# A change to a kernel

A Trainium2 kernel in raw Bass. Each change is traced through the code before it is run; then its result is given, and at the end why.

## The inputs

From the reference program:

~~~python
kernel_name = 'mk_gnn_resnorm_d4_gnn_r8_202e2d'
~~~

The reference program's inputs, by name, type and shape:

~~~text
x: float32 [256, 768]
src: int32 [4096]
dst: int32 [4096]
edge_type_3: int32 [4096]
L0_gnn_query_embs: float32 [8, 64, 768]
L0_gnn_W_rel1: float32 [3, 768, 768]
L0_gnn_W_root1: float32 [768, 768]
L0_gnn_b1: float32 [768]
L0_gnn_W_rel2: float32 [3, 768, 768]
L0_gnn_W_root2: float32 [768, 768]
L0_gnn_b2: float32 [768]
L0_gnn_Wg: float32 [768, 1536]
L0_gnn_bg: float32 [768]
L0_gnn_Wq: float32 [768, 1536]
L0_gnn_bq: float32 [768]
L1_gnn_W1: float32 [768, 768]
L1_gnn_b1: float32 [768]
L1_gnn_W2: float32 [768, 768]
L1_gnn_b2: float32 [768]
L2_gnn_W: float32 [768, 768]
L2_gnn_b: float32 [768]
L3_gnn_W1: float32 [3, 768, 768]
L3_gnn_q1: float32 [768, 4]
L3_gnn_k1: float32 [768, 4]
L3_gnn_b1: float32 [768]
L3_gnn_W2: float32 [3, 768, 768]
L3_gnn_q2: float32 [768, 1]
L3_gnn_k2: float32 [768, 1]
L3_gnn_b2: float32 [768]
~~~

## The kernel

This version passes the check below. Parts that the changes do not touch are left out, as marked.

~~~python
from contextlib import ExitStack
import concourse.bass as bass
from concourse import mybir
P = 128
N = 256
NM = N // P
F = 768
FC = F // P
FH = F // 2
E = 4096
EC = E // P
R = 3
B = 8
NB = N // B
L = 64
LH = 32
NJ = 4
JS = NB // NJ
STEPS = B * JS
HEADS = (4, 1)
BANKS = 8
RING = 7
HOT = 4
ATT = 4
LAG = 3
CHUNKS = (slice(0, 512), slice(512, 2 * F))
REDS = STEPS + LAG
BIG = 1e30
EPS = 1e-5
EPS_Z = 1e-16
SLOPE = 0.2
ALU = mybir.AluOpType
ACT = mybir.ActivationFunctionType
AX = mybir.AxisListType
# ... lines 35 to 39 left out
WEIGHTS = ["WgT_q"]
GATE_AT = []
# ... lines 42 to 48 left out
BY_POOL = [WEIGHTS.index(_n) for _n in ("WgT_q", "W1_1", "W2_0")]
def plan_tiles():
# ... lines 51 to 71 left out
    t += [(("out", 1, m, h), "V") for m in range(NM) for h in range(2)]
    t += [(("xT", 1, c), "S") for c in range(FC)]
    t += [(("Yg", 2, m, h), "S") for m in range(NM) for h in range(2)]
    t += [(("out", 2, m, h), "V") for m in range(NM) for h in range(2)]
    t += [(("xT", 2, c), "S") for c in range(FC)]
    for k in range(2):
        t += [(("KT", k), "A"), (("QN", k), "A")]
        t += [(("Kb", k, i), "V") for i in range((HEADS[k] * R + 1) // 2)]
        t += [(("Yr", k, r, m, h), "A") for r in range(R) for m in range(NM) for h in range(2)]
        t += [(("PT", k, m, h, s), "AV"[s]) for m in range(NM) for h in range(HEADS[k]) for s in range(NM)]
        if k == 0:
            t += [(("att", m, h), "V") for m in range(NM) for h in range(2)]
            t += [(("hT", c), "S") for c in range(FC)]
        else:
            t += [(("out", 3, m, h), "V") for m in range(NM) for h in range(2)]
    return t
TILES = plan_tiles()
NUMBER = {name: i for i, (name, _) in enumerate(TILES)}
KIND = dict(TILES)
DRAINS = {name: sum((e == "A") == (KIND[name] == "A") for _, e in TILES[:i + 1]) for name, i in NUMBER.items()}
HIGHS = {name: sum(e == "S" for _, e in TILES[:i + 1]) for name, i in NUMBER.items()}
def build(nc, a, out):
    ctx = ExitStack()
    with ctx:
        def sem(name):
            return ctx.enter_context(nc.semaphore(name))
        def sb(name, shape, dt=F32, stack=ctx):
            return stack.enter_context(nc.sbuf_tensor(name, shape, dt))
# ... lines 100 to 103 left out
        HA = sb("colsA", [P, 2, FC, N], F32R)
        HB = sb("colsB", [P, 2, FC, N], F32R)
        QX = sb("qi_cols", [P, 2, FC, N], F32R)
        TY = sb("y_rows", [P, NM, F])
# ... lines 108 to 111 left out
        ident = sb("ident", [P, P])
        sel = sb("gate_select", [P, JS, P], F32R)
# ... lines 114 to 119 left out
        QN = sb("q_of_node", [P, NM, R * 2 * HEADS[0]])
        KT = window[0:R * 2 * HEADS[0], :]
# ... lines 122 to 148 left out
        with ExitStack() as stage:
            sb("moving_stays_1", [P, B, 2, F], F32R, stage)
            Y = sb("products", [P, 2, NM, R, F], F32R, stage)
        with ExitStack() as stage:
            U = sb("edge_scores", [P, NM, HEADS[0], R, N], F32, stage)
            PT = sb("edge_weights_T", [P, NM, HEADS[0], R, N], F32, stage)
            Yf = sb("rgat_products", [P, NM, R, F], F32, stage)
            xplus = sb("x_plus_bias", [P, NM, F], F32, stage)
            brow = sb("bias_rows", [P, 2, F], F32, stage)
            xrows = sb("x_rows", [P, NM, F], F32, stage)
        with ExitStack() as stage:
            Yg = sb("gcn_products", [P, 2, 2, NM, F], F32R, stage)
        def flat(t):
            return t[:, :, :].rearrange("p c n -> p (c n)")
        hot = [hot_rows[:, i, :] for i in range(HOT)]
        qT = [t[:, :, :, :].rearrange("p a c n -> p (a c n)").rearrange("p (c l) -> p c l", c=FC) for t in (HA, QX)]
        hg = HB[:, :, :, :].rearrange("p a c n -> p a (c n)").rearrange("p a (m f) -> p a m f", m=NM)
        alpha = att[:, 0, :, :].rearrange("p h f -> p (h f)").rearrange("p (c n) -> p c n", c=FC)
        thT = att[:, 1, :, :].rearrange("p h f -> p (h f)").rearrange("p (c n) -> p c n", c=FC)
        wq_rows = [TY[:, 0, :], TY[:, 1, :], att[:, 0, 1, :]]
        yrows = TY
        hide = AnT[:, 0]
        elu_m = U[:, 0, 0:2, :, :].rearrange("p h r n -> p (h r n)").rearrange("p (m f) -> p m f", m=NM)
        att_flat = [att[:, i, :, :].rearrange("p h f -> p (h f)") for i in range(ATT)]
        qrep_flat = [qrep[:, u, :, :].rearrange("p h f -> p (h f)") for u in range(2)]
        Mt_graph = Mt[:, :, :, :].rearrange("p b h f -> p b (h f)")
        ps = ctx.enter_context(nc.psum_tensor("ps", [P, BANKS, 512], F32))
        gsum = [ps[:, 3 * i:3 * i + 3, :].rearrange("p b n -> p (b n)") for i in range(2)]
        gqi = [ps[:, 6 + h, 0:FH] for h in range(2)]
        def psum(name, width, parts=P):
            return ps[0:parts, NUMBER[name] % BANKS, 0:width]
        tile_full = sem("tile_full")
        drained = {"A": sem("drained_by_act"), "V": sem("drained_by_dve")}
# ... lines 182 to 186 left out
        tile_high = sem("tile_high")
# ... lines 188 to 193 left out
        sel_made = sem("sel_made")
# ... lines 195 to 219 left out
        AFTER = {"h0": 0, "gate0": FC, "h1": 2 * FC, "gcn": 3 * FC}
# ... lines 221 to 224 left out
        dve_chain = sem("dve_chain")
        var_ready = sem("var_ready")
        std_ready = sem("std_ready")
        x_ready = sem("x_ready")
        brow_in = sem("brow_in")
        xplus_ready = sem("xplus_ready")
        u_ready = sem("u_ready")
        nmax_ready = sem("nmax_ready")
        e_ready = sem("e_ready")
        p_ready = sem("p_ready")
        elu_min = sem("elu_min")
        elu_exp = sem("elu_exp")
        elu_rows = sem("elu_rows")
        bias1_in = sem("bias1_in")
        out_done = sem("out_done")
        block = ctx.enter_context(nc.Block())
        def wait_drained(eng, *names):
            most = {}
            for name in names:
                e = "A" if KIND[name] == "A" else "V"
                most[e] = max(most.get(e, 0), DRAINS[name])
            for e, n in most.items():
                eng.wait_ge(drained[e], n)
        def wait_split(eng, n):
            i = (n - 1) // FC
            same = sum((k in BY_POOL) == (i in BY_POOL) for k in range(i))
            eng.wait_ge(low_by_pool if i in BY_POOL else low_by_dve, same * FC + (n - 1) % FC + 1)
        def wait_full(eng, name):
            eng.wait_ge(tile_full, NUMBER[name] + 1)
        def place_hg(queue, m):
            for q in range(B // NM):
                b = m * (B // NM) + q
                for part in range(2):
                    rows = hg[q * NB:(q + 1) * NB, part, m, :].bitcast(F32)
                    queue.dma_start(Mt[(2 + part) * LH:(3 + part) * LH, b, :, :].bitcast(F32),
                                    rows.unsqueeze(1).broadcast_to([NB, 2, F])).then_inc(hg_in[b], 16)
        @block.sync
        def _(sp):
            for k, name in enumerate(("dst", "src", "etype")):
                sp.dma_start(idx[:, k, :], a[name].rearrange("(p c) -> p c", p=P)).then_inc(ints_in, 16)
            loaded = [0]
            def load_until(i, chunk=0):
                while loaded[0] < min(i * FC + chunk, len(WEIGHTS) * FC):
                    j = loaded[0]
                    if j >= RING:
                        sp.wait_ge(chunks_used, j - RING + 1)
                    w = a[WEIGHTS[j // FC]].rearrange("(c p) n -> p c n", p=P)
                    sp.dma_start(raw[:, j % RING, :], w[:, j % FC, :]).then_inc(raw_in[j % RING], 16)
                    loaded[0] += 1
            qT_rows = a["qT"].rearrange("(c p) n -> p c n", p=P)
            sp.dma_start(q_raw[:, :, :], qT_rows).then_inc(q_in, 16)
            load_until(1, 1)
            sp.dma_start(x_raw[:, :, :], a["xT"].rearrange("(c p) n -> p c n", p=P)).then_inc(x_in, 16)
            sp.dma_start(bg_raw[:, :], a["bg"]).then_inc(small_in, 16)
            sp.dma_start(bcol[:, :, :], a["bias_cols"]).then_inc(small_in, 16)
            for k in range(2):
                sp.dma_start(qk[k][:, :, :], a[f"qk{k}"]).then_inc(small_in, 16)
            q_rows = a["q"].rearrange("(b h l) f -> b l h f", h=2, l=LH)
            def place_q(g, b, u):
                for n in range(NJ):
                    sp.dma_start(qrep[n * LH:(n + 1) * LH, u, :, :],
                                 q_rows[bass.ds(b, 1), :, :, :].rearrange("o l h f -> (o l) h f")).then_inc(
                        qrep_in[u], 16)
            for g in range(2):
                load_until(GATE_AT[g] - 1, 1)
                wait_drained(sp, ("agg", g, FC - 1))
                for u in range(2):
                    place_q(g, u, u)
                load_until(GATE_AT[g], 1)
                for m in range(NM):
                    wait_drained(sp, ("hg", g, m, 1))
                    place_hg(sp, m)
                load_until(GATE_AT[g] + 1, 1)
                with sp.Fori(1, B // 2) as i2:
                    for u in range(2):
                        sp.wait_ge(prod_ready, i2 * (4 * JS) + (4 + 2 * (STEPS * g + JS * (u - 1))))
                        place_q(g, i2 * 2 + u, u)
            sp.wait_ge(prods_summed, 2 * REDS)
            sp.dma_start(xrows[:, :, :], a["x"].rearrange("(m p) f -> p m f", p=P)).then_inc(x_rows_in, 16)
            for k in range(2):
                sp.dma_start(brow[:, k, :], a[f"brow{k}"].partition_broadcast(P)).then_inc(brow_in, 16)
            load_until(WEIGHTS.index("gcn3"))
            sp.wait_ge(xplus_ready, 1)
            sp.dma_start(brow[:, 0, :], a["brow2"].partition_broadcast(P)).then_inc(brow_in, 16)
            load_until(WEIGHTS.index("W1_0"), 1)
            sp.wait_ge(xplus_ready, 2)
            sp.dma_start(brow[:, 1, :], a["brow3"].partition_broadcast(P)).then_inc(bias1_in, 16)
            load_until(len(WEIGHTS))
            for m in range(NM):
                sp.wait_ge(x_ready, 2 * (NM * 3 + m + 1))
                sp.dma_start(out[m * P:(m + 1) * P, :], xrows[:, m, :]).then_inc(out_done, 16)
            sp.wait_ge(out_done, 16 * NM)
        @block.gpsimd
        def _(pool):
            pool.iota(iota_i[:, :], [[1, F]], base=0, channel_multiplier=0).then_inc(iota_made, 1)
            pool.memset(ident[:, :], 0.0).then_inc(const_made, 1)
            pool.memset(window[:, :], 0.0).then_inc(const_made, 1)
            pool.wait_ge(const_made, 2)
# ... lines 323 to 336 left out
            def split_weight(i):
                for c in range(FC):
                    j = i * FC + c
                    pool.wait_ge(high_made, j + 1)
                    s = j % RING
                    pool.tensor_tensor(Wl[:, s, :], raw[:, s, :], Wh[:, s, :], ALU.subtract).then_inc(
                        low_by_pool, 1)
                    wait_split(pool, j + 1)
# ... lines 345 to 353 left out
            for part in range(2):
                for b2 in range(2):
                    for h in range(2):
                        p0 = (2 * b2 + h) * LH
                        dst = Mt[part * LH:(part + 1) * LH, b2:B:2, h, :].bitcast(F32)
                        pool.dma_start(dst, qg[p0:p0 + LH, part, :, :].bitcast(F32)).then_inc(qg_placed, 16)
            pool.sem_inc(halves_added, LAG)
            for g in range(2):
# ... lines 362 to 376 left out
            for k in range(3):
                pool.wait_ge(x_ready, 2 * NM * (k + 1))
                pool.wait_ge(brow_in, 16 * (2 if k < 2 else 3))
                for m in range(NM):
                    ins = pool.tensor_tensor(xplus[:, m, :], xrows[:, m, :], brow[:, k % 2, :], ALU.add)
                ins.then_inc(xplus_ready, 1)
            pool.wait_ge(xplus_ready, 3)
            for i in BY_POOL[1:]:
                split_weight(i)
        @block.tensor
        def _(pe):
            weight = [0]
            def product(out, x, y, start, stop):
                pe.matmul(out, x[0], y[0], start=start, stop=False, skip_group_check=True)
                pe.matmul(out, x[0], y[1], start=False, stop=False, skip_group_check=True)
                return pe.matmul(out, x[1], y[0], start=False, stop=stop, skip_group_check=True)
            def parts(t, *at):
                return [t[(slice(None), part) + at] for part in range(2)]
            def acquire(name):
                i = NUMBER[name]
                if i >= BANKS:
                    wait_drained(pe, TILES[i - BANKS][0])
            def stream(name, groups, operands, ready=None, first=True, last=True):
                i = weight[0]
                assert WEIGHTS[i] == name, (WEIGHTS[i], name)
# ... lines 402 to 419 left out
            def rows_product(name, tiles, cols, ready=None, first=True, by_rows=False):
                tiles = [(t, psum(t, FH)) for t in tiles]
                groups = [tiles[:2], tiles[2:]] if by_rows else [tiles]
                stream(name, groups,
                       lambda t, c, w: (cols(c, t[-2]), [p[:, t[-1] * FH:(t[-1] + 1) * FH] for p in w]), ready,
                       first)
            def cols_product(name, tiles, x, ready=None, first=True, last=True, by_tile=False):
                tiles = [(t, psum(t, N)) for t in tiles]
                stream(name, [[t] for t in tiles] if by_tile else [tiles],
                       lambda t, c, w: ([p[:, t[-1] * P:(t[-1] + 1) * P] for p in w], parts(x, c)), ready, first, last)
            def of(t):
                return lambda c, m: parts(t, c, slice(m * P, (m + 1) * P))
            def four(*name):
                return [name + (m, h) for m in range(NM) for h in range(2)]
            def six(*name):
                return [name + (c,) for c in range(FC)]
            def after(what):
                return lambda c: pe.wait_ge(cols_out, AFTER[what] + c + 1)
            def qk_rows(k, r):
                C = 2 * HEADS[k]
# ... lines 440 to 457 left out
            def qk_transposes(k):
                C = 2 * HEADS[k]
                acquire(("wqk", k))
                wait_drained(pe, ("wq", k, R - 1, 0), ("wq", k, R - 1, 1))
                for r in range(R):
                    for c in range(FC):
                        o = c * R * C + r * C
                        mm = pe.matmul(psum(("wqk", k), 512)[:, o:o + C], wq_rows[r][0:2 * C, c * P:(c + 1) * P],
                                       fold[k][:, :], start=True, stop=True)
                mm.then_inc(tile_full, 1)
# ... lines 468 to 483 left out
            def edge_chunk(c, u, first, last):
                pe.wait_ge(hot_ready, c + 1)
                for m in range(NM):
                    for h in range(2):
                        mm = pe.matmul(psum(("A", m, h), FH), hot[u][:, F + m * P:F + (m + 1) * P],
                                       hot[u][:, h * FH:(h + 1) * FH], start=first, stop=last,
                                       skip_group_check=True)
                mm.then_inc(hot_used, 1)
                return mm
# ... lines 493 to 513 left out
            for g in range(2):
# ... lines 515 to 531 left out
                def gate_sum(i, k):
                    if k % JS == 0:
                        pe.wait_ge(hg_placed, i * (B // NM) + (B * g + k // JS + 1))
                    for n in range(3):
                        if n < 2:
                            pe.wait_ge(prod_ready, i * STEPS + (2 * (STEPS * g + k) + 1 + n))
                        mm = pe.matmul(gsum[k % 2][:, n * 512:(n + 1) * 512], sel[:, k % JS, :],
                                       Mt_graph[:, bass.ds(i * (B // NM) + k // JS, 1), n * 512:(n + 1) * 512],
                                       start=True, stop=True)
                        if n != 1:
                            mm.then_inc(sum_ready, 1)
                def gate_reduce(k, added):
                    pe.wait_ge(halves_added, added)
                    z = P - NJ - k * NJ
                    for h in range(2):
                        mm = pe.matmul(gqi[h], window[:, z:z + P], att[:, k % ATT, 0, h * FH:(h + 1) * FH],
                                       start=(k == 0), stop=(k == STEPS // NM - 1), skip_group_check=True)
                    mm.then_inc(prods_summed, 1)
                wait_drained(pe, ("wq", g, R - 1, 0), ("wqk", g))
                pe.wait_ge(sel_made, 4)
                pe.wait_ge(att_clean, g + 1)
                if g == 0:
# ... lines 554 to 569 left out
                cols_product("WqT_h", six("alpha", g), HA, last=False)
                cols_product("WqT_q", six("alpha", g), QX, lambda c: wait_drained(pe, ("qiT", g, c)), first=False,
                             by_tile=(g == 1))
            for h in range(2):
# ... lines 574 to 580 left out
            def to_cols(tiles, rows, ready):
                for m in range(NM):
                    for t in tiles:
                        c = t[-1]
                        if m == 0:
                            acquire(t)
                        if c % (FC // 2) == 0:
                            ready(m, c // (FC // 2))
                        mm = pe.transpose(psum(t, N)[:, m * P:(m + 1) * P], rows[:, m, c * P:(c + 1) * P], ident[:, :])
                        if m == NM - 1:
                            mm.then_inc(tile_full, 1)
            def x_to_cols(k):
                to_cols(six("xT", k), xrows, lambda m, h: pe.wait_ge(x_ready, 2 * (NM * k + m) + h + 1))
            def x_chunk(k):
                return lambda c: wait_drained(pe, ("xT", k, c))
# ... lines 596 to 626 left out
            for k in range(2):
                H, C = HEADS[k], 2 * HEADS[k]
                x = (HB, HA)[k]
                acquire(("KT", k))
                for c in range(FC):
                    wait_drained(pe, ("hT", c) if k else ("xT", 2, c))
                    mm = product(psum(("KT", k), N, R * C), parts(wqk[k], c), parts(x, c), c == 0, c == FC - 1)
                mm.then_inc(tile_full, 1)
                wait_drained(pe, ("KT", k))
                acquire(("QN", k))
                for m in range(NM):
                    mm = pe.transpose(psum(("QN", k), 512)[:, m * R * C:(m + 1) * R * C],
                                      KT[0:R * C, m * P:(m + 1) * P], ident[0:R * C, 0:R * C])
                mm.then_inc(tile_full, 1)
                for i in range((H * R + 1) // 2):
                    acquire(("Kb", k, i))
                    for e in range(2 * i, min(2 * i + 2, H * R)):
                        col = (e % R) * C + H + e // R
                        mm = pe.matmul(psum(("Kb", k, i), 512)[:, (e % 2) * N:(e % 2 + 1) * N],
                                       ident[0:R * C, col:col + 1].broadcast_to([R * C, P]), KT[0:R * C, :],
                                       start=True, stop=True)
                    mm.then_inc(tile_full, 1)
                for r in range(R):
                    rows_product(f"W{k + 1}_{r}", four("Yr", k, r), of(x))
                for m in range(NM):
                    for h in range(H):
                        pe.wait_ge(p_ready, k * NM * HEADS[0] + m * H + h + 1)
                        for s in range(NM):
                            name = ("PT", k, m, h, s)
                            acquire(name)
                            for r in range(R):
                                mm = pe.transpose(psum(name, FH)[:, r * P:(r + 1) * P],
                                                  U[:, m, h, r, s * P:(s + 1) * P], ident[:, :])
                            mm.then_inc(tile_full, 1)
                wait_drained(pe, ("PT", k, NM - 1, H - 1, 0), ("PT", k, NM - 1, H - 1, 1),
                             ("Yr", k, R - 1, NM - 1, 1))
                for m in range(NM):
                    for h in range(2):
                        name = ("att", m, h) if k == 0 else ("out", 3, m, h)
                        acquire(name)
                        D = F // H if k == 0 else FH
                        for e in range(FH // D):
                            head = (2 * h + e) if k == 0 else 0
                            f0 = h * FH + e * D
                            for n in range(R * NM):
                                mm = pe.matmul(psum(name, FH)[:, e * D:(e + 1) * D],
                                               PT[:, n % NM, head, n // NM, m * P:(m + 1) * P],
                                               Yf[:, n % NM, n // NM, f0:f0 + D],
                                               start=(n == 0), stop=(n == R * NM - 1))
                        mm.then_inc(tile_full, 1)
                if k == 0:
                    to_cols([("hT", c) for c in range(FC)], yrows,
                            lambda m, h: pe.wait_ge(elu_rows, m + 1) if h == 0 else None)
        @block.scalar
        def _(act):
            def drain_copy(name, dst, src):
                wait_full(act, name)
                act.activation(dst, src, ACT.Copy).then_inc(drained["A"], 1)
            split = [0, 0]
            def split_to(i, chunk=0):
                for j in range(split[0], min(i * FC + chunk, len(WEIGHTS) * FC)):
                    act.wait_ge(raw_in[j % RING], 16 * (j // RING + 1))
                    act.activation(Wh[:, j % RING, :], raw[:, j % RING, :], ACT.Copy).then_inc(high_made, 1)
                    split[0] = j + 1
            def split_ahead(chunk=FC - 2):
                split[1] += 1
                split_to(split[1], chunk)
            def warm(function):
                act.activation(scratch[:, :], epsc[:, :], function)
            def split_high(name, dst, src):
                wait_full(act, name)
                act.activation(dst, src, ACT.Copy).then_inc(tile_high, 1)
            def four(*name):
                return [name + (m, h) for m in range(NM) for h in range(2)]
            act.wait_ge(q_in, 16)
            for k in range(2):
                c = slice(3 * k, 3 * k + 3)
                act.activation(qT[0][:, c, :], q_raw[:, c, :], ACT.Copy).then_inc(q_high, 1)
            split_to(1)
            act.wait_ge(small_in, 16 * 4)
            act.activation(bg[:, 0, :], bg_raw[:, :], ACT.Copy).then_inc(bg_high, 1)
            act.wait_ge(x_in, 16)
            act.activation(HB[:, 0, :, :], x_raw[:, :, :], ACT.Copy).then_inc(x_high, 1)
            for m in range(NM):
                drain_copy(("A", m, 0), Acnt[:, m, :, :].rearrange("p r n -> p (r n)")[:, 0:FH], psum(("A", m, 0), FH))
# ... lines 712 to 717 left out
            for g in range(2):
                def drain_qk(r):
                    drain_copy(("wq", g, r, 0), wq_rows[r][0:4 * HEADS[g], 0:FH], psum(("wq", g, r, 0), FH, 4 * HEADS[g]))
# ... lines 721 to 737 left out
                    wait_full(act, ("agg", g, c))
                    act.activation(Hf[:, c, :], psum(("agg", g, c), N), ACT.Relu,
                                   bias=bcol[:, g, c:c + 1]).then_inc(drained["A"], 1)
                split_ahead()
                for t in four("hg", g):
                    split_high(t, hg[:, 0, t[-2], t[-1] * FH:(t[-1] + 1) * FH], psum(t, FH))
                split_to(GATE_AT[g])
                drain_qk(R - 1)
                split_high(("wqk", g), wqk[g][:, 0, :, :].rearrange("p c n -> p (c n)"),
                           psum(("wqk", g), FC * R * 2 * HEADS[g]))
                warm(ACT.Sigmoid)
                def sigmoids(first, end):
                    with act.Fori(first // 2, end // 2) as i:
                        for k in range(2):
                            for n in range(2):
                                act.wait_ge(sum_ready, i * 4 + (2 * STEPS * g + 2 * k + n + 1))
                                v = gsum[k][:, CHUNKS[n]]
                                act.activation(v, v, ACT.Sigmoid).then_inc(sig_ready, 1)
                def drain_qi(m):
                    act.wait_ge(prods_summed, REDS * g + LAG + STEPS // NM * (m + 1))
                    for h in range(2):
                        ins = act.activation(yrows[:, m, h * FH:(h + 1) * FH], gqi[h], ACT.Copy)
                    ins.then_inc(qi_rows, 1)
                half = STEPS // NM + LAG + 1
                sigmoids(0, half)
# ... lines 763 to 778 left out
            def layer_norm_std(k):
                warm(ACT.Sqrt)
                for m in range(NM):
                    act.wait_ge(var_ready, NM * k + m + 1)
                    act.activation(mv[:, m, 2:3], mv[:, m, 1:2], ACT.Sqrt, bias=epsc[:, :]).then_inc(std_ready, 1)
            def drain_x(k):
                for c in range(FC):
                    split_high(("xT", k, c), HB[:, 0, c, :], psum(("xT", k, c), N))
            def drain_gcn(k, slot):
                split_to(split[1] + 1)
                for t in four("Yg", k):
                    if t[-2:] == (1, 0):
                        split_ahead(3)
                    split_high(t, Yg[:, 0, slot, t[-2], t[-1] * FH:(t[-1] + 1) * FH], psum(t, FH))
# ... lines 793 to 804 left out
            drain_gcn(2, 0)
            layer_norm_std(2)
            drain_x(2)
            for k in range(2):
                H, C = HEADS[k], 2 * HEADS[k]
                split_to(split[1] + 1)
                drain_copy(("KT", k), KT[0:R * C, :], psum(("KT", k), N, R * C))
                drain_copy(("QN", k), QN[:, :, 0:R * C], psum(("QN", k), NM * R * C).rearrange("p (m c) -> p m c", m=NM))
                wait_drained(act, ("QN", k))
                for i in range((H * R + 1) // 2):
                    wait_full(act, ("Kb", k, i))
                    for e in range(2 * i, min(2 * i + 2, H * R)):
                        h, r = e // R, e % R
                        ins = act.activation(U[:, 0, h, r, :], psum(("Kb", k, i), 512)[:, (e % 2) * N:(e % 2 + 1) * N],
                                             ACT.Identity, bias=QN[:, 0, r * C + h:r * C + h + 1])
                    ins.then_inc(u_ready, 1)
                warm(ACT.Exp)
                def exps(m):
                    act.wait_ge(nmax_ready, NM * k + m + 1)
                    for h in range(H):
                        v = U[:, m, h, :, :].rearrange("p r n -> p (r n)")
                        act.activation(v, v, ACT.Exp, bias=smx[:, m, 1, h:h + 1]).then_inc(e_ready, 1)
                for r in range(R):
                    split_ahead()
                    if r == 0:
                        for m in range(NM):
                            exps(m)
                    for m in range(NM):
                        for h in range(2):
                            drain_copy(("Yr", k, r, m, h), Yf[:, m, r, h * FH:(h + 1) * FH], psum(("Yr", k, r, m, h), FH))
                for m in range(NM):
                    for h in range(H):
                        drain_copy(("PT", k, m, h, 0), PT[:, 0, h, :, m * P:(m + 1) * P],
                                   psum(("PT", k, m, h, 0), FH).rearrange("p (r n) -> p r n", r=R))
                if k == 0:
                    for m in range(NM):
                        act.wait_ge(elu_min, m + 1)
                        act.activation(elu_m[:, m, :], elu_m[:, m, :], ACT.Exp).then_inc(elu_exp, 1)
                    for c in range(FC):
                        split_high(("hT", c), HA[:, 0, c, :], psum(("hT", c), N))
            layer_norm_std(3)
        @block.vector
        def _(dve):
            links = [0]
            def link(ins):
                links[0] += 1
                ins.then_inc(dve_chain, 1)
                dve.wait_ge(dve_chain, links[0])
            def drain_copy(name, dst, src):
                wait_full(dve, name)
                dve.tensor_copy(dst, src).then_inc(drained["V"], 1)
            split = [0, 0]
            def split_to(i, chunk=0):
                for j in range(split[0], min(i * FC + chunk, len(WEIGHTS) * FC)):
                    if j // FC not in BY_POOL:
                        dve.wait_ge(high_made, j + 1)
                        s = j % RING
                        dve.tensor_tensor(Wl[:, s, :], raw[:, s, :], Wh[:, s, :], ALU.subtract).then_inc(low_by_dve, 1)
                    split[0] = j + 1
            def split_ahead(chunk=FC - 2):
                split[1] += 1
                split_to(split[1], chunk)
            def split_low(name, dst, src, high):
                dve.wait_ge(tile_high, HIGHS[name])
                dve.tensor_tensor(dst, src, high, ALU.subtract).then_inc(drained["V"], 1)
            def four(*name):
                return [name + (m, h) for m in range(NM) for h in range(2)]
            def half(t):
                return slice(t[-1] * FH, (t[-1] + 1) * FH)
            def split_cols(t, c, src):
                link(dve.tensor_copy(t[:, 0, c, :], src))
                dve.tensor_tensor(t[:, 1, c, :], src, t[:, 0, c, :], ALU.subtract).then_inc(cols_out, 1)
            def split_relu(g):
                for c in range(FC):
                    wait_drained(dve, ("agg", g, c))
                    split_cols(HA, c, Hf[:, c, :])
# ... lines 881 to 887 left out
            def one_hots(c, u, wait):
                if wait:
                    dve.wait_ge(hot_used, c - (HOT - 1))
                dve.tensor_scalar(hot[u][:, 0:F], iota_h[:, :], comb[:, bass.ds(c, 1)], None, ALU.is_equal)
                dve.tensor_scalar(hot[u][:, F:F + N], iota_h[:, 0:N], idxf[:, 0, bass.ds(c, 1)], None,
                                  ALU.is_equal).then_inc(hot_ready, 1)
# ... lines 894 to 900 left out
            for part in range(2):
                p0 = part * LH
                dve.tensor_copy(v[p0:p0 + LH], ident[p0:p0 + LH, p0:p0 + LH].unsqueeze(1).unsqueeze(1).broadcast_to(
                    [LH, JS, NJ, LH])).then_inc(sel_made, 1)
                p0 = (2 + part) * LH
                dve.tensor_copy(sel[p0:p0 + LH, :, :].rearrange("p j (n l) -> p (j n) l", n=NJ),
                                ident[p0:p0 + LH, p0:p0 + LH].unsqueeze(2).broadcast_to([LH, NB, LH])).then_inc(
                    sel_made, 1)
            for m in range(NM):
# ... lines 910 to 916 left out
            for m in range(NM):
                for r in range(R):
                    ins = dve.tensor_scalar(AnS[:, m, r, :], Acnt[:, m, r, :], cnt[:, m, 4 + r:5 + r], None, ALU.mult)
            ins.then_inc(graph_ready, 1)
            link(dve.tensor_tensor(AgS[:, :, :], Acnt[:, :, 0, :], Acnt[:, :, 1, :], ALU.add))
            link(dve.tensor_tensor(AgS[:, :, :], AgS[:, :, :], Acnt[:, :, 2, :], ALU.add))
# ... lines 923 to 927 left out
            for m in range(NM):
                ins = dve.tensor_scalar(AgS[:, m, :], AgS[:, m, :], cnt[:, m, 7:8], None, ALU.mult)
            ins.then_inc(graph_ready, 1)
            dve.wait_ge(small_in, 16 * 4)
            for k in range(2):
                C = 2 * HEADS[k]
                link(dve.tensor_copy(qks[k][:, :, 0, :], qk[k][:, :, :]))
                dve.tensor_tensor(qks[k][:, :, 1, :], qk[k][:, :, :], qks[k][:, :, 0, :], ALU.subtract).then_inc(
                    qk_split, 1)
                dve.tensor_tensor(fold[k][:, :], ident[0:2 * C, 0:C], ident[0:2 * C, C:2 * C], ALU.add).then_inc(
                    qk_split, 1)
            split_ahead()
# ... lines 940 to 944 left out
                def drain_qk(r):
                    drain_copy(("wq", g, r, 1), wq_rows[r][0:4 * HEADS[g], FH:F], psum(("wq", g, r, 1), FH, 4 * HEADS[g]))
# ... lines 947 to 1001 left out
                def statistics(t):
                    m, h = t[-2:]
                    wait_drained(dve, t)
                    ins = dve.bn_stats(stat[:, m, h, :], y_half(m, h))
                    if h == 1:
                        link(ins)
                        dve.bn_aggr(mv[:, m, 0:2], stat[:, m, :, :]).then_inc(var_ready, 1)
# ... lines 1009 to 1022 left out
            def y_half(m, h):
                return yrows[:, m, h * FH:(h + 1) * FH]
            def drain_x(k):
                for c in range(FC):
                    split_low(("xT", k, c), HB[:, 1, c, :], psum(("xT", k, c), N), HB[:, 0, c, :])
            def drain_gcn(k, slot):
                split_to(split[1] + 1)
                for t in four("Yg", k):
                    if t[-2:] == (1, 0):
                        split_ahead(3)
                    split_low(t, Yg[:, 1, slot, t[-2], half(t)], psum(t, FH), Yg[:, 0, slot, t[-2], half(t)])
            def residual(k):
                x = xrows if k == 0 else xplus
                normalise(k, [t for t, _ in TILES if t[:2] == ("out", k)], lambda m, h, tile: dve.tensor_tensor(
                    y_half(m, h), tile, x[:, m, h * FH:(h + 1) * FH], ALU.add))
            dve.wait_ge(x_rows_in, 16)
            residual(0)
            split_ahead(2)
            drain_x(0)
            dve.tensor_scalar(hide, Acnt[:, :, :, :], 0.0, -BIG, ALU.is_equal, ALU.mult)
            drain_gcn(0, 0)
            split_relu(2)
            drain_gcn(1, 1)
            dve.wait_ge(xplus_ready, 1)
            residual(1)
            drain_x(1)
            drain_gcn(2, 0)
            dve.wait_ge(xplus_ready, 2)
            residual(2)
            drain_x(2)
            for k in range(2):
                H, C = HEADS[k], 2 * HEADS[k]
                split_to(split[1] + 1)
                wait_drained(dve, ("QN", k))
                kb = (H * R + 1) // 2
                for i in range(kb):
                    dve.wait_ge(u_ready, k * ((HEADS[0] * R + 1) // 2) + i + 1)
                    for e in range(2 * i, min(2 * i + 2, H * R)):
                        h, r = e // R, e % R
                        ins = dve.tensor_scalar(U[:, 1, h, r, :], psum(("Kb", k, i), 512)[:, (e % 2) * N:(e % 2 + 1) * N],
                                                QN[:, 1, r * C + h:r * C + h + 1], None, ALU.add)
                    ins.then_inc(drained["V"], 1)
                wait_drained(dve, ("Kb", k, kb - 1))
                split_ahead()
                for m in range(NM):
                    v = U[:, m, 0:H, :, :].rearrange("p h r n -> p (h r n)")
                    link(dve.scalar_tensor_tensor(out=v, in0=v, scalar=SLOPE, in1=v, op0=ALU.mult, op1=ALU.max))
                    for h in range(H):
                        v = U[:, m, h, :, :].rearrange("p r n -> p (r n)")
                        ins = dve.tensor_tensor_reduce(v, v, hide[:, m, :, :].rearrange("p r n -> p (r n)"), 1.0,
                                                       -3e38, ALU.add, ALU.max, smx[:, m, 0, h:h + 1])
                    link(ins)
                    dve.tensor_scalar(smx[:, m, 1, 0:H], smx[:, m, 0, 0:H], -1.0, None, ALU.mult).then_inc(nmax_ready, 1)
                for m in range(NM):
                    for h in range(H):
                        dve.wait_ge(e_ready, k * NM * HEADS[0] + m * H + h + 1)
                        v = U[:, m, h, :, :].rearrange("p r n -> p (r n)")
                        ins = dve.tensor_tensor_reduce(v, v, Acnt[:, m, :, :].rearrange("p r n -> p (r n)"), 1.0,
                                                       0.0, ALU.mult, ALU.add, smx[:, m, 2, h:h + 1])
                        ins.then_inc(p_ready, 1)
                    dve.wait_ge(p_ready, k * NM * HEADS[0] + (m + 1) * H)
                    link(dve.tensor_scalar(smx[:, m, 3, 0:H], smx[:, m, 2, 0:H], EPS_Z, None, ALU.add))
                    link(dve.reciprocal(smx[:, m, 3, 0:H], smx[:, m, 3, 0:H]))
                for _ in range(2):
                    split_ahead()
                for m in range(NM):
                    for h in range(H):
                        drain_copy(("PT", k, m, h, 1), PT[:, 1, h, :, m * P:(m + 1) * P],
                                   psum(("PT", k, m, h, 1), FH).rearrange("p (r n) -> p r n", r=R))
                if k == 0:
                    D = F // H
                    dve.wait_ge(bias1_in, 16)
                    for m in range(NM):
                        for h in range(2):
                            wait_full(dve, ("att", m, h))
                            for e in range(2):
                                head = 2 * h + e
                                f = slice(head * D, (head + 1) * D)
                                ins = dve.scalar_tensor_tensor(out=yrows[:, m, f],
                                                               in0=psum(("att", m, h), FH)[:, e * D:(e + 1) * D],
                                                               scalar=smx[:, m, 3, head:head + 1], in1=brow[:, 1, f],
                                                               op0=ALU.mult, op1=ALU.add)
                            ins.then_inc(drained["V"], 1)
                        wait_drained(dve, ("att", m, 1))
                        t = yrows[:, m, :]
# ... lines 1108 to 1118 left out
def kernel(**inputs):
# ... lines 1120 to 1123 left out
    def cols(w):
        return np.ascontiguousarray(np.transpose(w))
    def chunks(v):
        return np.ascontiguousarray(np.swapaxes(v.reshape(FC, P, -1), 0, 1))
# ... lines 1128 to 1149 left out
    a = {k: nc.dram_tensor(f"in_{k}", x.shape, mb.dt.from_np(x.dtype), kind="ExternalInput").ap()
         for k, x in arrays.items()}
    out = nc.dram_tensor("out_x", (N, F), mb.dt.float32, kind="ExternalOutput").ap()
# ... lines 1153 to 1156 left out
~~~

## The check

Each version is built for the chip and then run in the instruction-level simulator with its race detector on. The run must end, and the outputs must be finite and agree with the reference within bounds. A version can fail by a data race, a semaphore race, a deadlock, NaN or inf, wrong values, a read of memory that it has not written, or a refusal by the build. The simulator fills memory that was never written with NaN and refuses most reads of bytes that still belong to an earlier tile.

## Change 1, to the kernel above

~~~diff
--- before.py
+++ after.py
@@ -75,10 +75,10 @@
     t += [(("out", 2, m, h), "V") for m in range(NM) for h in range(2)]
     t += [(("xT", 2, c), "S") for c in range(FC)]
     for k in range(2):
-        t += [(("KT", k), "A"), (("QN", k), "A")]
+        t += [(("KT", k), "S"), (("QN", k), "A")]
         t += [(("Kb", k, i), "V") for i in range((HEADS[k] * R + 1) // 2)]
-        t += [(("Yr", k, r, m, h), "A") for r in range(R) for m in range(NM) for h in range(2)]
-        t += [(("PT", k, m, h, s), "AV"[s]) for m in range(NM) for h in range(HEADS[k]) for s in range(NM)]
+        t += [(("Yr", k, r, m, h), "AS"[k]) for r in range(R) for m in range(NM) for h in range(2)]
+        t += [(("PT", k, m, h, s), "S" if k else "AV"[s]) for m in range(NM) for h in range(HEADS[k]) for s in range(NM)]
         if k == 0:
             t += [(("att", m, h), "V") for m in range(NM) for h in range(2)]
             t += [(("hT", c), "S") for c in range(FC)]
@@ -90,7 +90,7 @@
 KIND = dict(TILES)
 DRAINS = {name: sum((e == "A") == (KIND[name] == "A") for _, e in TILES[:i + 1]) for name, i in NUMBER.items()}
 HIGHS = {name: sum(e == "S" for _, e in TILES[:i + 1]) for name, i in NUMBER.items()}
-def build(nc, a, out):
+def build(nc, a, result):
     ctx = ExitStack()
     with ctx:
         def sem(name):
@@ -157,6 +157,10 @@
             brow = sb("bias_rows", [P, 2, F], F32, stage)
             xrows = sb("x_rows", [P, NM, F], F32, stage)
         with ExitStack() as stage:
+            U1 = sb("edge_scores_1", [P, NM, 1, R, N], F32, stage)
+            PTs = sb("edge_weights_T_split", [P, 2, NM, R, N], F32R, stage)
+            Ys = sb("rgat_products_split", [P, 2, NM, R, F], F32R, stage)
+        with ExitStack() as stage:
             Yg = sb("gcn_products", [P, 2, 2, NM, F], F32R, stage)
         def flat(t):
             return t[:, :, :].rearrange("p c n -> p (c n)")
@@ -168,6 +172,9 @@
         wq_rows = [TY[:, 0, :], TY[:, 1, :], att[:, 0, 1, :]]
         yrows = TY
         hide = AnT[:, 0]
+        scores = [U, U1]
+        KTs = sel[0:R * 2 * HEADS[0], 0:4, :].rearrange("p j n -> p (j n)").rearrange("p (a n) -> p a n", a=2)
+        ones_at = sel[0:R * 2 * HEADS[0], 4, 0:R * 2 * HEADS[0]]
         elu_m = U[:, 0, 0:2, :, :].rearrange("p h r n -> p (h r n)").rearrange("p (m f) -> p m f", m=NM)
         att_flat = [att[:, i, :, :].rearrange("p h f -> p (h f)") for i in range(ATT)]
         qrep_flat = [qrep[:, u, :, :].rearrange("p h f -> p (h f)") for u in range(2)]
@@ -228,6 +235,7 @@
         x_ready = sem("x_ready")
         brow_in = sem("brow_in")
         xplus_ready = sem("xplus_ready")
+        kt_rows = sem("kt_rows")
         u_ready = sem("u_ready")
         nmax_ready = sem("nmax_ready")
         e_ready = sem("e_ready")
@@ -312,7 +320,7 @@
             load_until(len(WEIGHTS))
             for m in range(NM):
                 sp.wait_ge(x_ready, 2 * (NM * 3 + m + 1))
-                sp.dma_start(out[m * P:(m + 1) * P, :], xrows[:, m, :]).then_inc(out_done, 16)
+                sp.dma_start(result[m * P:(m + 1) * P, :], xrows[:, m, :]).then_inc(out_done, 16)
             sp.wait_ge(out_done, 16 * NM)
         @block.gpsimd
         def _(pool):
@@ -633,6 +641,8 @@
                     mm = product(psum(("KT", k), N, R * C), parts(wqk[k], c), parts(x, c), c == 0, c == FC - 1)
                 mm.then_inc(tile_full, 1)
                 wait_drained(pe, ("KT", k))
+                pe.wait_ge(kt_rows, k + 1)
+                pe.wait_ge(sel_made, 5)
                 acquire(("QN", k))
                 for m in range(NM):
                     mm = pe.transpose(psum(("QN", k), 512)[:, m * R * C:(m + 1) * R * C],
@@ -642,9 +652,11 @@
                     acquire(("Kb", k, i))
                     for e in range(2 * i, min(2 * i + 2, H * R)):
                         col = (e % R) * C + H + e // R
+                        row = ones_at[0:R * C, col:col + 1].broadcast_to([R * C, P])
+                        pe.matmul(psum(("Kb", k, i), 512)[:, (e % 2) * N:(e % 2 + 1) * N],
+                                  row, KTs[0:R * C, 0, :], start=True, stop=False, skip_group_check=True)
                         mm = pe.matmul(psum(("Kb", k, i), 512)[:, (e % 2) * N:(e % 2 + 1) * N],
-                                       ident[0:R * C, col:col + 1].broadcast_to([R * C, P]), KT[0:R * C, :],
-                                       start=True, stop=True)
+                                       row, KTs[0:R * C, 1, :], start=False, stop=True, skip_group_check=True)
                     mm.then_inc(tile_full, 1)
                 for r in range(R):
                     rows_product(f"W{k + 1}_{r}", four("Yr", k, r), of(x))
@@ -656,7 +668,7 @@
                             acquire(name)
                             for r in range(R):
                                 mm = pe.transpose(psum(name, FH)[:, r * P:(r + 1) * P],
-                                                  U[:, m, h, r, s * P:(s + 1) * P], ident[:, :])
+                                                  scores[k][:, m, h, r, s * P:(s + 1) * P], ident[:, :])
                             mm.then_inc(tile_full, 1)
                 wait_drained(pe, ("PT", k, NM - 1, H - 1, 0), ("PT", k, NM - 1, H - 1, 1),
                              ("Yr", k, R - 1, NM - 1, 1))
@@ -668,11 +680,15 @@
                         for e in range(FH // D):
                             head = (2 * h + e) if k == 0 else 0
                             f0 = h * FH + e * D
+                            out = psum(name, FH)[:, e * D:(e + 1) * D]
                             for n in range(R * NM):
-                                mm = pe.matmul(psum(name, FH)[:, e * D:(e + 1) * D],
-                                               PT[:, n % NM, head, n // NM, m * P:(m + 1) * P],
-                                               Yf[:, n % NM, n // NM, f0:f0 + D],
-                                               start=(n == 0), stop=(n == R * NM - 1))
+                                r, src, dst, first, last = n // NM, n % NM, slice(m * P, (m + 1) * P), n == 0, n == R * NM - 1
+                                if k == 0:
+                                    mm = pe.matmul(out, PT[:, src, head, r, dst], Yf[:, src, r, f0:f0 + D],
+                                                   start=first, stop=last)
+                                else:
+                                    mm = product(out, parts(PTs, src, r, dst), parts(Ys, src, r, slice(f0, f0 + D)),
+                                                 first, last)
                         mm.then_inc(tile_full, 1)
                 if k == 0:
                     to_cols([("hT", c) for c in range(FC)], yrows,
@@ -741,11 +757,11 @@
                 split_ahead()
                 for t in four("hg", g):
                     split_high(t, hg[:, 0, t[-2], t[-1] * FH:(t[-1] + 1) * FH], psum(t, FH))
+                warm(ACT.Sigmoid)
                 split_to(GATE_AT[g])
                 drain_qk(R - 1)
                 split_high(("wqk", g), wqk[g][:, 0, :, :].rearrange("p c n -> p (c n)"),
                            psum(("wqk", g), FC * R * 2 * HEADS[g]))
-                warm(ACT.Sigmoid)
                 def sigmoids(first, end):
                     with act.Fori(first // 2, end // 2) as i:
                         for k in range(2):
@@ -808,21 +824,22 @@
             for k in range(2):
                 H, C = HEADS[k], 2 * HEADS[k]
                 split_to(split[1] + 1)
-                drain_copy(("KT", k), KT[0:R * C, :], psum(("KT", k), N, R * C))
+                split_high(("KT", k), KTs[0:R * C, 0, :], psum(("KT", k), N, R * C))
+                act.activation(KT[0:R * C, :], psum(("KT", k), N, R * C), ACT.Copy).then_inc(kt_rows, 1)
                 drain_copy(("QN", k), QN[:, :, 0:R * C], psum(("QN", k), NM * R * C).rearrange("p (m c) -> p m c", m=NM))
                 wait_drained(act, ("QN", k))
                 for i in range((H * R + 1) // 2):
                     wait_full(act, ("Kb", k, i))
                     for e in range(2 * i, min(2 * i + 2, H * R)):
                         h, r = e // R, e % R
-                        ins = act.activation(U[:, 0, h, r, :], psum(("Kb", k, i), 512)[:, (e % 2) * N:(e % 2 + 1) * N],
+                        ins = act.activation(scores[k][:, 0, h, r, :], psum(("Kb", k, i), 512)[:, (e % 2) * N:(e % 2 + 1) * N],
                                              ACT.Identity, bias=QN[:, 0, r * C + h:r * C + h + 1])
                     ins.then_inc(u_ready, 1)
                 warm(ACT.Exp)
                 def exps(m):
                     act.wait_ge(nmax_ready, NM * k + m + 1)
                     for h in range(H):
-                        v = U[:, m, h, :, :].rearrange("p r n -> p (r n)")
+                        v = scores[k][:, m, h, :, :].rearrange("p r n -> p (r n)")
                         act.activation(v, v, ACT.Exp, bias=smx[:, m, 1, h:h + 1]).then_inc(e_ready, 1)
                 for r in range(R):
                     split_ahead()
@@ -831,11 +848,20 @@
                             exps(m)
                     for m in range(NM):
                         for h in range(2):
-                            drain_copy(("Yr", k, r, m, h), Yf[:, m, r, h * FH:(h + 1) * FH], psum(("Yr", k, r, m, h), FH))
+                            t, f = ("Yr", k, r, m, h), slice(h * FH, (h + 1) * FH)
+                            if k == 0:
+                                drain_copy(t, Yf[:, m, r, f], psum(t, FH))
+                            else:
+                                split_high(t, Ys[:, 0, m, r, f], psum(t, FH))
                 for m in range(NM):
                     for h in range(H):
-                        drain_copy(("PT", k, m, h, 0), PT[:, 0, h, :, m * P:(m + 1) * P],
-                                   psum(("PT", k, m, h, 0), FH).rearrange("p (r n) -> p r n", r=R))
+                        for src in range(NM):
+                            t = ("PT", k, m, h, src)
+                            v, dst = psum(t, FH).rearrange("p (r n) -> p r n", r=R), slice(m * P, (m + 1) * P)
+                            if k == 1:
+                                split_high(t, PTs[:, 0, src, :, dst], v)
+                            elif src == 0:
+                                drain_copy(t, PT[:, 0, h, :, dst], v)
                 if k == 0:
                     for m in range(NM):
                         act.wait_ge(elu_min, m + 1)
@@ -1039,6 +1065,7 @@
             residual(0)
             split_ahead(2)
             drain_x(0)
+            dve.tensor_copy(ones_at, ident[0:R * 2 * HEADS[0], 0:R * 2 * HEADS[0]]).then_inc(sel_made, 1)
             dve.tensor_scalar(hide, Acnt[:, :, :, :], 0.0, -BIG, ALU.is_equal, ALU.mult)
             drain_gcn(0, 0)
             split_relu(2)
@@ -1052,6 +1079,7 @@
             drain_x(2)
             for k in range(2):
                 H, C = HEADS[k], 2 * HEADS[k]
+                split_low(("KT", k), KTs[0:R * C, 1, :], psum(("KT", k), N, R * C), KTs[0:R * C, 0, :])
                 split_to(split[1] + 1)
                 wait_drained(dve, ("QN", k))
                 kb = (H * R + 1) // 2
@@ -1059,16 +1087,16 @@
                     dve.wait_ge(u_ready, k * ((HEADS[0] * R + 1) // 2) + i + 1)
                     for e in range(2 * i, min(2 * i + 2, H * R)):
                         h, r = e // R, e % R
-                        ins = dve.tensor_scalar(U[:, 1, h, r, :], psum(("Kb", k, i), 512)[:, (e % 2) * N:(e % 2 + 1) * N],
+                        ins = dve.tensor_scalar(scores[k][:, 1, h, r, :], psum(("Kb", k, i), 512)[:, (e % 2) * N:(e % 2 + 1) * N],
                                                 QN[:, 1, r * C + h:r * C + h + 1], None, ALU.add)
                     ins.then_inc(drained["V"], 1)
                 wait_drained(dve, ("Kb", k, kb - 1))
                 split_ahead()
                 for m in range(NM):
-                    v = U[:, m, 0:H, :, :].rearrange("p h r n -> p (h r n)")
+                    v = scores[k][:, m, 0:H, :, :].rearrange("p h r n -> p (h r n)")
                     link(dve.scalar_tensor_tensor(out=v, in0=v, scalar=SLOPE, in1=v, op0=ALU.mult, op1=ALU.max))
                     for h in range(H):
-                        v = U[:, m, h, :, :].rearrange("p r n -> p (r n)")
+                        v = scores[k][:, m, h, :, :].rearrange("p r n -> p (r n)")
                         ins = dve.tensor_tensor_reduce(v, v, hide[:, m, :, :].rearrange("p r n -> p (r n)"), 1.0,
                                                        -3e38, ALU.add, ALU.max, smx[:, m, 0, h:h + 1])
                     link(ins)
@@ -1076,7 +1104,7 @@
                 for m in range(NM):
                     for h in range(H):
                         dve.wait_ge(e_ready, k * NM * HEADS[0] + m * H + h + 1)
-                        v = U[:, m, h, :, :].rearrange("p r n -> p (r n)")
+                        v = scores[k][:, m, h, :, :].rearrange("p r n -> p (r n)")
                         ins = dve.tensor_tensor_reduce(v, v, Acnt[:, m, :, :].rearrange("p r n -> p (r n)"), 1.0,
                                                        0.0, ALU.mult, ALU.add, smx[:, m, 2, h:h + 1])
                         ins.then_inc(p_ready, 1)
@@ -1084,11 +1112,23 @@
                     link(dve.tensor_scalar(smx[:, m, 3, 0:H], smx[:, m, 2, 0:H], EPS_Z, None, ALU.add))
                     link(dve.reciprocal(smx[:, m, 3, 0:H], smx[:, m, 3, 0:H]))
                 for _ in range(2):
-                    split_ahead()
+                    if k == 0:
+                        split_ahead()
+                if k == 1:
+                    for r in range(R):
+                        if r > 0:
+                            split_ahead()
+                        for t in four("Yr", k, r):
+                            split_low(t, Ys[:, 1, t[-2], r, half(t)], psum(t, FH), Ys[:, 0, t[-2], r, half(t)])
                 for m in range(NM):
                     for h in range(H):
-                        drain_copy(("PT", k, m, h, 1), PT[:, 1, h, :, m * P:(m + 1) * P],
-                                   psum(("PT", k, m, h, 1), FH).rearrange("p (r n) -> p r n", r=R))
+                        for src in range(NM):
+                            t = ("PT", k, m, h, src)
+                            v, dst = psum(t, FH).rearrange("p (r n) -> p r n", r=R), slice(m * P, (m + 1) * P)
+                            if k == 1:
+                                split_low(t, PTs[:, 1, src, :, dst], v, PTs[:, 0, src, :, dst])
+                            elif src == 1:
+                                drain_copy(t, PT[:, 1, h, :, dst], v)
                 if k == 0:
                     D = F // H
                     dve.wait_ge(bias1_in, 16)
~~~

### Trace

1. The diff in order.
- `plan_tiles`: KT becomes kind "S"; Yr and PT of k=1 become "S". `DRAINS`/`HIGHS` shift, bank numbers do not.
- `build`: `out` renamed `result`.
- New stage: `U1`, `PTs`, `Ys`.
- Views: `scores`; `KTs` and `ones_at` inside `sel`.
- New semaphore `kt_rows`; the output DMA uses `result`.
- PE: two waits before QN; Kb becomes two matmuls; PT transposes `scores[k]`; k=1 aggregation uses `product`.
- ACT: `warm(ACT.Sigmoid)` moves earlier; KT is read twice; Yr and PT of k=1 use `split_high`.
- DVE: `ones_at` copy with `sel_made` 5; KT, Yr and PT `split_low`; `split_ahead` calls move.

2. Tile kinds. For k=1 the order is KT(S), QN(A), two Kb(V), twelve Yr(S), four PT(S), four out(V). DVE increments `drained["V"]` in the order KT, Kb0, Kb1, Yr by r, PT by (m, src), and then the out tiles. ACT raises `tile_high` as KT, Yr, PT, which matches `HIGHS`. For k=0, `"AS"[0]` leaves Yr as A and PT alternates A/V. DVE copies only src 1 and ACT only src 0, in list order. The counts agree.

3. Rename. In the PE block `out = psum(name, FH)[...]` is a local. The result DMA now reads `result`, so nothing is shadowed. The call in `kernel` is among the lines left out.

4. New stage bytes per partition: U1 2·3·256·4 = 6144, PTs 12288, Ys 36864, together 55296. The edge stage is 24576+24576+18432+3·6144 = 86016, so the stage maximum does not rise. If it starts at the same base, U1 lies on U bytes 0–6144 (`elu_m` included), PTs on 6144–18432 of U, and Ys on the rest of U, all of PT, and Yf up to its byte 6144. `xplus`, `brow` and `xrows` begin at 67584 and are not touched.

5. Is old data still in use when these are written? The first U1 write waits for `("Kb", 1, 0)` full. PE reaches it after KT(1), which waits on `("hT", c)`, whose transposes wait on `elu_rows`. The `elu_m` work and the k=0 U transposes precede that. Ys high waits for Yr(1) full, after the k=0 att matmuls that read PT and Yf; matmuls complete in program order by the Trainium skill's TensorE page. PTs waits for PT(1) full, later still. This closes.

6. Who writes the new buffers? `scores[1]` m=0 is written by ACT for r=0,1,2, and m=1 by DVE. Ys gets high by ACT and low by DVE for every m, r, h. PTs gets both parts for each src and dst. PE waits on `("PT", 1, 1, 0, 1)` through V, and that count includes every earlier Yr and PT drain. `parts(PTs, src, r, dst)` gives `PTs[:, part, src, r, dst]`, P by P; the Ys operand has 384 columns. Shapes agree.

7. `sel` reuse. NB=32, JS=8. KTs uses j 0–3 (512 columns) on partitions 0–23; `ones_at` uses j=4, columns 0–23. DVE writes `ones_at` after `drain_x(0)`, which waits on `tile_high` from ACT, which waits on a PE transpose issued after both gate loops. The last `sel` read has finished. The fifth `sel_made` increment therefore cannot meet the wait for 4. KTs of k=1 is written after KT(1) is full, past the Kb reads of k=0. Both are closed.

8. Kb matmuls. In one bank, e=0 writes columns 0–255 with start and then an add; e=1 does the same on 256–511. The second start clears the bank's bits, but the first pair is already complete. Both operands are F32R, written by ACT or DVE under an F32R name. This holds.

9. Deadlock at k=1 with RING=7. Number tiles from hT0=0: KT 6, QN 7, Kb 8–9, Yr0 10–13, Yr1 14–17, Yr2 18–21, PT 22–25, out 26–29. Yr1 needs 6–9 drained; Yr2 needs Yr0; PT needs Yr1; out needs Yr2. Could DVE hold Yr0 while PE blocks ACT? DVE reaches Yr0 after `e_ready`; ACT's exps come after its W2_1 chunks 0–3, which need only W2_0 chunks 0–2 used. That is true without any Yr drain.

10. Middle trip, r=1. ACT's call finishes W2_1 chunks 4–5 and makes W2_2 0–3, needing W2_1 chunk 2 used at most. PE can use chunks 0–3 because DVE's earlier `split_ahead()` made those lows. DVE then drains Yr0 and makes lows 4–5. For r=2, W2_2 chunks 4–5 need W2_1 4–5 used, and those are available. The body of `stream` is partly left out, but this dependence has no visible cycle.

11. KT at the top of the k loop. DVE `split_low` now waits for ACT's high, behind ACT's `split_to(split[1] + 1)`. Its raw chunks need uses of weights PE has already finished before KT. No cycle is visible.

12. Moved warm: Copy is a filler function in each table set by the skill's ScalarE page, so the later copies stay valid. `warm` still writes only `scratch` on ACT.

13. KT reads in PSUM. ACT issues `split_high(("KT", k), KTs[0:R * C, 0, :], psum(("KT", k), N, R * C))`, whose completion raises `tile_high`. Its next instruction is `act.activation(KT[0:R * C, :], psum(("KT", k), N, R * C), ACT.Copy).then_inc(kt_rows, 1)`. DVE runs `split_low(("KT", k), ...)`, whose wait is `dve.wait_ge(tile_high, HIGHS[name])`. Is that DVE read ordered against ACT's second read of the same bank?

14. `tile_high` is raised by the first ACT read only. `kt_rows` is waited on only by PE: `pe.wait_ge(kt_rows, k + 1)`. ACT's second read does not wait on `drained["V"]`. So ACT and DVE both read bank `NUMBER[("KT", k)] % 8`, partitions 0–23 (0–5 for k=1), 256 columns, with nothing between them. DVE is already parked there after `drain_x(2)`, so the two start nearly together. The skill's PSUM page says that a ScalarE read and a VectorE read of one bank and quadrant at once raise `PSUM_COLLISION`, reads against reads included.

15. Does another path order this pair? Kb is the comparison: DVE waits `u_ready`, raised on the last ACT read of that bank, so it starts after ACT. In other splits the ACT reads are already complete at `tile_high`. KT alone has a second ACT read after the signal. The pair stays open for both k.

16. Weighing. Slots, counts, overlays and the weight ring close. The fault is the unordered ACT and DVE access to the KT bank, first met at k=0. No value is overwritten in the code's terms, so the doubt is whether the checker reports read against read; the rule counts it as a bank conflict. The forecast is a race report there.

Verdict before the run: it fails with a data race (chance of passing: 40 in 100).

### Result

The version failed with a data race.

~~~text
PsumBankConflict: PSUM bank conflict (core 0): DVE READ(ps) and the earlier Activation READ(ps) both use PSUM bank 6, partitions 0-31, and nothing orders them: the earlier instruction is Activation instruction #572 and engine DVE is only synchronized with Activation instructions through #571.
Prior Instruction I-6117 : ACT Activation out=[dt.float32@ones_window_set:[[256, 24], [1, 256]]] in=[dt.float32@ps_set+3072:[[4096, 24], [1, 256]], 0, 1, 0] func=ActivationFunctionType.Copy  update:S[kt_rows]++1
Current Instruction I-7526 : DVE TensorTensor wait:S[tile_high]>=91 out=[dt.float32r@gate_select_set+256:[[1024, 24], [1, 256]]] in=[dt.float32@ps_set+3072:[[4096, 24], [1, 256]], dt.float32r@gate_select_set:[[1024, 24], [1, 256]]] op=AluOpType.subtract  update:S[drained_by_dve]++1
~~~

## Trying a fix

Step 14 found this fault: Activation #572 is the `kt_rows` copy into `KT`, while DVE's `split_low`, waiting `tile_high>=91`, is ordered only through #571; both read PSUM bank 6. A repair must raise `tile_high` on the last ACT read; swapping the reads supplies that.

~~~diff
--- before.py
+++ after.py
@@ -825,6 +825,7 @@
                 H, C = HEADS[k], 2 * HEADS[k]
                 split_to(split[1] + 1)
+                wait_full(act, ("KT", k))
+                act.activation(KT[0:R * C, :], psum(("KT", k), N, R * C), ACT.Copy).then_inc(kt_rows, 1)
                 split_high(("KT", k), KTs[0:R * C, 0, :], psum(("KT", k), N, R * C))
-                act.activation(KT[0:R * C, :], psum(("KT", k), N, R * C), ACT.Copy).then_inc(kt_rows, 1)
                 drain_copy(("QN", k), QN[:, :, 0:R * C], psum(("QN", k), NM * R * C).rearrange("p (m c) -> p m c", m=NM))
                 wait_drained(act, ("QN", k))
~~~

`tile_high` now completes with the second ACT read, and ACT is in order, so DVE starts after both, as `u_ready` already arranges for Kb. `wait_full` covers the first read; no count changes, and PE still waits on `kt_rows` and the DVE drain. The remaining risk is a fault hidden behind the first, in the overlays of `U1`, `PTs` and `Ys`, the left-out part of `stream`, or the numerical bounds. The trace closed the printed orderings, which outweighs that risk. Chance of passing: 85 in 100.

The patched version passed the check.

The run confirms that the swap removes the report and that no hidden fault shows in the check; the patched version was not run on a chip. The patch cures the fault and keeps the whole change. It gives up only the forbidden overlap of the two reads. "A repair must raise `tile_high` on the last ACT read" is too strict: a DVE wait on `kt_rows` would also order them. No hunk, the moved `warm` included, is proven alone.

## Why change 1 failed

The deciding rule is that two engines may not use one PSUM bank and quadrant at once, reads against reads included; it is in the message and on the PSUM page of the Trainium skill. Before the change, KT had a single ACT `drain_copy` and no DVE reader, so the lines needed no such order. On a chip, an overlap would give status 1004 and colliding reads that return wrong data, by that page (not run).

The trace in hindsight. Steps 13 to 15 decided it.

Step 10 has one wrong count. "W2_2 chunks 4–5 need W2_1 4–5 used" is wrong: by `j - RING + 1` a chunk needs the chunk seven before it used, which gives W2_1 chunks 3 and 4. Its conclusion does not change.

Step 14's "so the two start nearly together" is a guess about timing, not needed for the finding. Step 3 rested on the left-out call in `kernel`, and step 10 on the partly printed `stream`; the patched version passed with both as they are. The first result settles step 16's doubt: the checker does report read against read.

To carry over. When a PSUM tile gains an access on one engine while another engine also uses its bank and quadrant, check that every such pair of accesses is ordered, in either direction, even if both only read. A semaphore raised on an earlier access does not cover a later one on the same engine.
